# A change to a kernel

A Trainium2 kernel in Tile for eight cores. Each change is traced through the code before it is run; then its result is given, and at the end why.

## The inputs

From the reference program:

~~~python
kernel_name = 'mk_seq_preln_d2_jaxref_r8_a04901'
~~~

The reference program's inputs, by name, type and shape, before any split over the cores:

~~~text
L0_attn_x: bfloat16 [4, 512, 256]
L0_attn_W_q: bfloat16 [256, 256]
L0_attn_W_k: bfloat16 [256, 256]
L0_attn_W_v: bfloat16 [256, 256]
L0_attn_W_o: bfloat16 [256, 256]
L0_ffn_Wr: bfloat16 [256, 12]
L0_ffn_br: bfloat16 [12]
L0_ffn_w1: bfloat16 [12, 256, 640]
L0_ffn_b1: bfloat16 [12, 640]
L0_ffn_w2: bfloat16 [12, 640, 256]
L0_ffn_b2: bfloat16 [12, 256]
L0_ffn_Wp1: bfloat16 [256, 128]
L0_ffn_bp1: bfloat16 [128]
L0_ffn_Wp2: bfloat16 [128, 1]
L0_ffn_bp2: bfloat16 [1]
L1_attn_kv_k: bfloat16 [32, 128, 256]
L1_attn_kv_v: bfloat16 [32, 128, 256]
L1_attn_Wq: bfloat16 [256, 256]
L1_attn_Wo: bfloat16 [256, 256]
L1_ffn_gate_w: bfloat16 [8, 256]
L1_ffn_w_gate: bfloat16 [8, 256, 176]
L1_ffn_w_up: bfloat16 [8, 256, 176]
L1_ffn_w_down: bfloat16 [8, 176, 256]
L1_ffn_shgate_w: bfloat16 [256]
L1_ffn_shw_gate: bfloat16 [256, 352]
L1_ffn_shw_up: bfloat16 [256, 352]
L1_ffn_shw_down: bfloat16 [352, 256]
~~~

## The kernel

This version passes the check below.

~~~python
import numpy as np
import concourse.bass as bass
import concourse.tile as tile
from concourse import mybir
from concourse.masks import make_identity
from contextlib import ExitStack
BF = mybir.dt.bfloat16
HF = mybir.dt.float16
F32 = mybir.dt.float32
I32 = mybir.dt.int32
ACT = mybir.ActivationFunctionType
OP = mybir.AluOpType
AX = mybir.AxisListType
GROUP = [list(range(8))]
NH = 1760
NT = 14
def input_shard_spec():
    return {"L0_attn_x": ("core_a", None, None)}
def kernel(tc, ins, outs):
    nc = tc.nc
    PE, V, A, G = nc.tensor, nc.vector, nc.scalar, nc.gpsimd
    ins = {k: v[tuple(slice(None) for _ in v.shape)] for k, v in ins.items()}
    x = ins["L0_attn_x"]
    out = outs[0][:, :, :]
    with ExitStack() as es:
        pf = es.enter_context(tc.psum_pool(name="pf", bufs=1))
        F = lambda s, d, n: pf.tile(s, d, name=n, tag="f", bufs=1)
        const = es.enter_context(tc.sbuf_pool(name="const", bufs=1))
        wp = es.enter_context(tc.sbuf_pool(name="wp", bufs=1))
        act = es.enter_context(tc.sbuf_pool(name="act", bufs=1))
        es2 = es.enter_context(ExitStack())
        early = es2.enter_context(tc.sbuf_pool(name="early", bufs=1))
        sp = es2.enter_context(tc.sbuf_pool(name="a0", bufs=1))
        kvp = es2.enter_context(tc.sbuf_pool(name="kvp", bufs=1))
        A.preload_act_table_set("natural_log_exp_and_others")
        quarter = nc.sync.snap(nc.sync.partition_id() % 4)
        xb = early.tile([128, 4, 2, 256], BF, name="xb")
        xo = x.rearrange("g (c p) d -> c p g d", p=128)
        for j in range(4):
            idx = quarter if j == 0 else nc.sync.snap((quarter + j) % 4)
            nc.sync.dma_start(out=xb[:, j, :, :], in_=xo[bass.ds(idx, 1)].rearrange("o p g d -> p (o g) d"))
        def load(name, shape, src, eng=nc.sync, dtype=BF, pool=None):
            t = (pool or wp).tile(shape, dtype, name=name)
            eng.dma_start(out=t[:], in_=src)
            return t
        kt2 = lambda a: a.rearrange("(k p) e -> p k e", p=128)
        wq = load("wq", [128, 2, 256], kt2(ins["L0_attn_W_q"]), nc.scalar, pool=early)
        wk = load("wk", [128, 2, 256], kt2(ins["L0_attn_W_k"]), nc.scalar, pool=early)
        wv = load("wv", [128, 2, 256], kt2(ins["L0_attn_W_v"]), nc.scalar, pool=early)
        wo = load("wo", [128, 2, 256], kt2(ins["L0_attn_W_o"]), nc.scalar, pool=early)
        kf = ins["L1_attn_kv_k"].rearrange("n b d -> (n b) d").rearrange("(p t) d -> p t d", t=32)
        vf = ins["L1_attn_kv_v"].rearrange("n b d -> (n b) d").rearrange("(p t) d -> p t d", t=32)
        kraw, vraw, w1, w2, bulk = [None] * 8, [None] * 8, [None] * 12, [None] * 12, []
        SYNC = mybir.DependencyInfo(mybir.DependencyClass.Sync, mybir.DependencyReason.DATA)
        def big(out_, in_):
            d = nc.sync.dma_start(out=out_, in_=in_)
            if len(bulk) >= 3:
                tc.add_manual_dep(d.ins, bulk[-3].ins.name, SYNC)
            if held:
                tc.add_manual_dep(d.ins, held.pop().ins.name, SYNC)
            bulk.append(d)
        held = []
        def hold(inst):
            held[:] = [inst]
        def load_kv(dst, src, c):
            t = kvp.tile([128, 4, 256], BF, name="kv", tag="kv", bufs=8)
            big(t[:], src[:, c * 4:(c + 1) * 4, :])
            dst[c] = t
        def load_w(e):
            w1[e] = wp.tile([128, 2, 640], BF, name=f"w1_{e}")
            big(w1[e][:], kt2(ins["L0_ffn_w1"][e]))
            w2[e] = wp.tile([128, 5, 256], BF, name=f"w2_{e}")
            big(w2[e][:], ins["L0_ffn_w2"][e].rearrange("(t p) h -> p t h", p=128))
        wr = load("wr", [128, 2, 12], kt2(ins["L0_ffn_Wr"]), nc.scalar)
        br = load("br", [1, 12], ins["L0_ffn_br"].rearrange("(o e) -> o e", o=1), nc.scalar)
        b1 = load("b1", [60, 128], ins["L0_ffn_b1"].rearrange("e (t p) -> (e t) p", p=128), nc.scalar)
        for c in range(4):
            load_kv(kraw, kf, c)
        for e in range(5):
            load_w(e)
        for e in range(5, 10):
            load_w(e)
        b2 = load("b2", [12, 256], ins["L0_ffn_b2"])
        wp1 = load("wp1", [128, 2, 128], kt2(ins["L0_ffn_Wp1"]))
        bp1 = load("bp1", [1, 128], ins["L0_ffn_bp1"].rearrange("(o p) -> o p", o=1))
        wp2 = load("wp2", [1, 128], ins["L0_ffn_Wp2"].rearrange("p o -> o p"))
        bp2 = load("bp2", [1, 1], ins["L0_ffn_bp2"].rearrange("(p o) -> p o", o=1))
        wq1 = load("wq1", [128, 2, 256], kt2(ins["L1_attn_Wq"]), pool=early)
        wo1 = load("wo1", [128, 2, 256], kt2(ins["L1_attn_Wo"]), pool=early)
        gw = load("gw", [8, 256], ins["L1_ffn_gate_w"], pool=early)
        shg = load("shg", [1, 256], ins["L1_ffn_shgate_w"].rearrange("(o d) -> o d", o=1), pool=early)
        idf = const.tile([128, 128], F32, name="idf")
        make_identity(nc, idf[:])
        idb = const.tile([128, 128], BF, name="idb")
        G.tensor_copy(idb[:], idf[:])
        idh = const.tile([128, 128], HF, name="idh")
        idi = G.tensor_copy(idh[:], idf[:])
        onesf = const.tile([128, 128], F32, name="onesf")
        V.memset(onesf[:], 1.0)
        epst = const.tile([128, 1], F32, name="epst")
        V.memset(epst[:], 1e-5)
        parm = const.tile([128, 2], F32, name="parm")
        V.reduce_sum(parm[:], idf[:].rearrange("p (a b d) -> p b a d", b=2, d=16), axis=AX.XY)
        sel9f = const.tile([9, NT * 128], BF, name="sel9f")
        vp = wp.tile([128, 32, 16, 32], BF, name="vp")
        with tc.issue_after(idi.ins):
            G.memset(sel9f[:], 1.0)
            G.affine_select(out=sel9f[:, 0:1408].rearrange("k (e i) -> k e i", e=8), in_=sel9f[:, 0:1408].rearrange("k (e i) -> k e i", e=8),
                            compare_op=OP.is_equal, fill=0.0, base=0, pattern=[[-1, 8], [0, 176]], channel_multiplier=1)
            G.affine_select(out=sel9f[:, 1408:1792], in_=sel9f[:, 1408:1792],
                            compare_op=OP.is_equal, fill=0.0, base=-8, pattern=[[0, 384]], channel_multiplier=1)
            for c in range(4):
                G.memset(vp[:, c * 8:(c + 1) * 8, :, 16:32], 1.0)
        def rstd(var, n, pool, nm):
            ln = pool.tile([128, n, 1], F32, name=f"ln{nm}")
            A.activation(ln[:], var, ACT.Ln, bias=epst[:])
            rs = pool.tile([128, n, 1], F32, name=f"rs{nm}")
            ex = A.activation(rs[:], ln[:], ACT.Exp, scale=-0.5)
            return rs, ex
        def ln_stats(xs, pool, nm):
            n = len(xs)
            mv = pool.tile([128, n, 2], F32, name=f"mv{nm}")
            for i, xx in enumerate(xs):
                st = pool.tile([128, 6], F32, name=f"st{nm}{i}")
                V.bn_stats(st[:], xx)
                V.bn_aggr(mv[:, i, :], st[:])
            return mv
        def ln_apply(xs, outs_, mv, pool, nm, act_from=99):
            n = len(xs)
            rs, ex = rstd(mv[:, :, 1:2], n, pool, nm)
            if act_from < n:
                nb = pool.tile([128, n, 1], F32, name=f"nb{nm}")
                V.scalar_tensor_tensor(nb[:], mv[:, :, 0:1], -1.0, rs[:], OP.mult, OP.mult)
            for i, xx in enumerate(xs):
                if i < act_from:
                    V.tensor_scalar(outs_[i], xx, mv[:, i, 0:1], rs[:, i, :], OP.subtract, OP.mult)
                else:
                    A.activation(outs_[i], xx, ACT.Identity, bias=nb[:, i, :], scale=rs[:, i, :])
            return ex
        kT1 = act.tile([128, 2, 4096], BF, name="kT1")
        mine8 = act.tile([8, 128], F32, name="mine8")
        wp2b = act.tile([128, 128], F32, name="wp2b")
        thr = act.tile([128, 1], F32, name="thr")
        vbase = nc.vector.snap((nc.vector.partition_id() // 4) * 4)
        x1 = act.tile([128, 2, 256], F32, name="x1")
        x2 = act.tile([128, 2, 256], F32, name="x2")
        acc = act.tile([128, 2, 256], F32, name="acc")
        xTb = act.tile([128, 2, 2, 128], HF, name="xTb")
        mwf = act.tile([128, 2, 12], F32, name="mwf")
        mwT = act.tile([12, 2, 128], HF, name="mwT")
        qe = act.tile([128, 2, 2, 2, 128], HF, name="qe")
        b1T = act.tile([128, 60], F32, name="b1T")
        wqT = act.tile([128, 2, 256], BF, name="wqT")
        woT = act.tile([128, 2, 256], BF, name="woT")
        g9 = act.tile([128, 2, 9], F32, name="g9")
        wp1f = act.tile([128, 2, 128], F32, name="wp1f")
        on = act.tile([128, 2, 256], HF, name="on")
        def moe_up(g, ph):
            hrs = [act.tile([128, 5, 128], HF, name="hr", tag="hr", bufs=12) for _ in range(12)]
            jobs = []
            for q in range(3):
                jobs += [[(e, t) for t in range(4)] for e in range(4 * q, 4 * q + 4)] + [[(e, 4) for e in range(4 * q, 4 * q + 4)]]
            for job in jobs:
                hp = ph([128, 4, 128], F32, "hp")
                for i, (e, t) in enumerate(job):
                    for k in range(2):
                        PE.matmul(hp[:, i, :], w1[e][:, k, t * 128:(t + 1) * 128], xTb[:, g, k, :], start=(k == 0), stop=(k == 1))
                for i, (e, t) in enumerate(job):
                    bb = b1T[:, e * 5 + t:e * 5 + t + 1]
                    if i % 2 == 0:
                        A.activation(hrs[e][:, t, :], hp[:, i, :], ACT.Relu, bias=bb)
                    else:
                        V.tensor_scalar(hrs[e][:, t, :], hp[:, i, :], bb, 0.0, OP.add, OP.max)
            return hrs
        def moe_down(g, hrs, py):
            for e in range(12):
                yp = py([128, 256], F32, "yp")
                for t in range(5):
                    PE.matmul(yp[:], hrs[e][:, t, :], w2[e][:, t, :], start=(t == 0), stop=(t == 4))
                if e == 0:
                    V.tensor_scalar(acc[:, g, :], yp[:], mwf[:, g, e:e + 1], None, OP.mult)
                else:
                    V.scalar_tensor_tensor(acc[:, g, :], yp[:], mwf[:, g, e:e + 1], acc[:, g, :], OP.mult, OP.add)
                if e == 6:
                    bp = py([128, 256], F32, "bp")
                    PE.matmul(bp[:], mwT[:, g, :], b2[:], start=True, stop=True)
                    V.tensor_add(acc[:, g, :], bp[:], acc[:, g, :])
        def moe(g, ph, py):
            def relu(hr, t, src, e):
                bb = b1T[:, e * 5 + t:e * 5 + t + 1]
                V.tensor_scalar(hr[:, t, :], src, bb, 0.0, OP.add, OP.max)
            def up(dst, e, t):
                for k in range(2):
                    PE.matmul(dst, w1[e][:, k, t * 128:(t + 1) * 128], xTb[:, g, k, :], start=(k == 0), stop=(k == 1))
            def scale_add(src, e):
                if e == 0:
                    V.tensor_scalar(acc[:, g, :], src, mwf[:, g, e:e + 1], None, OP.mult)
                else:
                    V.scalar_tensor_tensor(acc[:, g, :], src, mwf[:, g, e:e + 1], acc[:, g, :], OP.mult, OP.add)
            prev = None
            for e in range(13):
                if e < 12:
                    hr = act.tile([128, 5, 128], HF, name="hr", tag="hr", bufs=12)
                    hp = ph([128, 4, 128], F32, "hp")
                    for t in range(4):
                        up(hp[:, t, :], e, t)
                    yield
                    for t in range(4):
                        relu(hr, t, hp[:, t, :], e)
                    yield
                yp = py([128, 512], F32, "yp")
                if e < 12:
                    up(yp[:, 256:384], e, 4)
                if prev is not None:
                    for t in range(5):
                        PE.matmul(yp[:, 0:256], prev[:, t, :], w2[e - 1][:, t, :], start=(t == 0), stop=(t == 4))
                if e == 12:
                    PE.matmul(yp[:, 256:512], mwT[:, g, :], b2[:], start=True, stop=True)
                yield
                if e < 12:
                    relu(hr, 4, yp[:, 256:384], e)
                if prev is not None:
                    scale_add(yp[:, 0:256], e - 1)
                if e == 12:
                    V.tensor_add(acc[:, g, :], yp[:, 256:512], acc[:, g, :])
                prev = hr
                yield
        gate_mm = []
        def gate_q(g, pt_, sp, idle):
            pT = pt_([128, 2], F32, "pT")
            for k in range(2):
                PE.matmul(pT[:, k:k + 1], acc[:, g, k * 128:(k + 1) * 128], onesf[:, 0:1], start=True, stop=True)
            yield
            pTs = sp.tile([128, 2], F32, name=f"pTs{g}")
            V.tensor_scalar(pTs[:], pT[:], 1.0 / 512.0, None, OP.mult)
            yield
            z1 = pt_([1, 128], F32, "z1")
            for k in range(2):
                PE.matmul(z1[:], pTs[:, k:k + 1], wp1f[:, k, :], start=(k == 0), stop=(k == 1))
            yield
            zm = sp.tile([1, 128], F32, name=f"zm{g}")
            V.scalar_tensor_tensor(zm[:], bp1[:], 0.25, z1[:], OP.mult, OP.add)
            yield
            zall = sp.tile([8, 128], F32, name=f"zall{g}")
            with tc.collective(replica_groups=GROUP, shared_outs=[zall[:]], sems=1) as cc:
                (recv,) = cc.sems
                cc.remote_dma_broadcast_einops(zall[:], zm[:], remote_sem=recv, repeat="R p f -> S (R p) f")
                cc.wait_inc(recv, 16, acquire=[zall[:]])
            xs = sp.tile([128, 256], F32, name=f"xs{g}")
            V.tensor_add(xs[:], acc[:, g, :], x1[:, g, :])
            for _ in range(idle):
                yield
            zb = pt_([128, 128], F32, "zb")
            gate_mm.append(PE.matmul(zb[:], mine8[:], zall[:], start=True, stop=True))
            yield
            zs = sp.tile([128, 128], F32, name=f"zs{g}")
            gp = sp.tile([128, 1], F32, name=f"gp{g}")
            V.scalar_tensor_tensor(zs[:], zb[:], 0.0, wp2b[:], OP.max, OP.mult, accum_out=gp[:])
            V.tensor_scalar(gp[:], gp[:], thr[:], -0.8, OP.is_gt, OP.mult)
            V.scalar_tensor_tensor(x2[:, g, :], acc[:, g, :], gp[:], xs[:], OP.mult, OP.add)
            mv = ln_stats([x2[:, g, :]], sp, f"c{g}")
            yield
            yield
            xn2 = sp.tile([128, 256], HF, name=f"xn2{g}")
            ln_apply([x2[:, g, :]], [xn2[:]], mv, sp, f"c{g}")
            yield
            tp = pt_([128, 2, 128], HF, "tpx")
            for k in range(2):
                PE.transpose(tp[:, k, :], xn2[:, k * 128:(k + 1) * 128], idh[:])
            yield
            xT2 = sp.tile([128, 2, 128], HF, name=f"xT2{g}")
            V.tensor_copy(xT2[:], tp[:])
            yield
            qp = pt_([128, 2, 128], F32, "qp")
            for hf in range(2):
                for k in range(2):
                    PE.matmul(qp[:, hf, :], wqT[:, k, hf * 128:(hf + 1) * 128], xT2[:, k, :], start=(k == 0), stop=(k == 1))
            yield
            V.tensor_scalar(qe[:, g, :, 0, :], qp[:], parm[:, 0:1], None, OP.mult)
            if g == 0:
                A.activation(qe[:, g, :, 1, :], qp[:], ACT.Copy, scale=parm[:, 1:2])
            else:
                V.tensor_scalar(qe[:, g, :, 1, :], qp[:], parm[:, 1:2], None, OP.mult)
            yield
        def ffn(g, ph, sp, tail):
            tp = ph([128, 2, 128], HF, "tpo")
            for k in range(2):
                PE.transpose(tp[:, k, :], on[:, g, k * 128:(k + 1) * 128], idh[:])
            yield
            onT = sp.tile([128, 2, 128], HF, name="onT")
            V.tensor_copy(onT[:], tp[:])
            yield
            xp = ph([128, 256], F32, "xp")
            for k in range(2):
                PE.matmul(xp[:], onT[:, k, :], woT[:, k, :], start=(k == 0), stop=(k == 1))
            yield
            x3 = sp.tile([128, 256], F32, name="x3")
            V.tensor_add(x3[:], xp[:], x2[:, g, :])
            mv = ln_stats([x3[:]], sp, "d")
            yield
            yield
            xn3 = sp.tile([128, 256], F32, name="xn3")
            ex = ln_apply([x3[:]], [xn3[:]], mv, sp, "d")
            yield
            tp = ph([128, 2, 128], F32, "tpf")
            for k in range(2):
                PE.transpose(tp[:, k, :], xn3[:, k * 128:(k + 1) * 128], idf[:])
            yield
            xTb3 = sp.tile([128, 2, 128], HF, name="xTb3")
            xTf = sp.tile([128, 2, 128], F32, name="xTf")
            V.tensor_copy(xTf[:], tp[:])
            V.tensor_copy(xTb3[:], tp[:])
            yield
            lp = ph([128, 9], F32, "lp")
            for k in range(2):
                PE.matmul(lp[:], xTf[:, k, :], g9[:, k, :], start=(k == 0), stop=(k == 1))
            yield
            lg = sp.tile([128, 9], F32, name="lg")
            V.tensor_copy(lg[:], lp[:])
            m8 = sp.tile([128, 8], F32, name="m8")
            V.max(m8[:], lg[:, 0:8])
            nm = sp.tile([128, 1], F32, name="nm")
            V.tensor_scalar(nm[:], m8[:, 0:1], -1.0, None, OP.mult)
            cf = sp.tile([128, 8], F32, name="cf")
            V.tensor_scalar(cf[:], lg[:, 0:8], m8[:, 1:2], None, OP.is_ge)
            yield
            yield
            ex = sp.tile([128, 8], F32, name="ex")
            exi = A.activation(ex[:], lg[:, 0:8], ACT.Exp, bias=nm[:])
            if tail:
                with tc.issue_after(exi.ins):
                    A.preload_act_table_set("silu_and_others")
            sg = sp.tile([128, 1], F32, name="sg")
            A.activation(sg[:], lg[:, 8:9], ACT.Tanh, scale=0.5)
            s2 = sp.tile([128, 1], F32, name="s2")
            V.scalar_tensor_tensor(cf[:], ex[:], 1.0, cf[:], OP.mult, OP.mult, accum_out=s2[:])
            V.reciprocal(s2[:], s2[:])
            cmb = sp.tile([128, 9], HF, name="cmb")
            w = 1.0 if tail else 0.5
            V.tensor_scalar(cmb[:, 0:8], cf[:], s2[:], w, OP.mult, OP.mult)
            V.tensor_scalar(cmb[:, 8:9], sg[:], 0.5 * w, 0.5 * w, OP.mult, OP.add)
            yield
            ctp = ph([9, 128], HF, "ctp")
            PE.transpose(ctp[:], cmb[:], idh[:])
            yield
            cT = sp.tile([9, 128], HF, name="cT")
            V.tensor_copy(cT[:], ctp[:])
            yield
            cbs = sp.tile([128, NT, 128], HF, name="cbs")
            for c in range(4):
                n = min(4, NT - c * 4)
                cb = ph([128, n, 128], F32, "cb")
                for i in range(n):
                    PE.matmul(cb[:, i, :], sel9f[:, (c * 4 + i) * 128:(c * 4 + i + 1) * 128], cT[:], start=True, stop=True)
                yield
                V.tensor_copy(cbs[:, c * 4:c * 4 + n, :], cb[:])
                yield
            h3 = sp.tile([128, NT, 128], HF, name="h3")
            step = 2 if tail else 1
            for t0 in range(0, NT, step):
                gu = ph([128, 2, step, 128], F32, "gu")
                rs = [128 if t0 + i < 13 else 96 for i in range(step)]
                for i in range(step):
                    t = t0 + i
                    cs = slice(t * 128, t * 128 + rs[i])
                    for k in range(2):
                        PE.matmul(gu[0:rs[i], 0, i, :], wg[:, k, cs], xTb3[:, k, :], start=(k == 0), stop=(k == 1))
                    for k in range(2):
                        PE.matmul(gu[0:rs[i], 1, i, :], wu[:, k, cs], xTb3[:, k, :], start=(k == 0), stop=(k == 1))
                yield
                parts = [(0, step, rs[0])] if len(set(rs)) == 1 else [(0, 1, 128), (1, 2, 96)]
                for a, b, r in parts:
                    sl = slice(t0 + a, t0 + b)
                    th_ = sp.tile([128, 2, 128], HF, name="th", tag="th", bufs=7)
                    if tail:
                        A.activation(th_[0:r, a:b, :], gu[0:r, 0, a:b, :], ACT.Silu)
                        V.tensor_mul(h3[0:r, sl, :], th_[0:r, a:b, :], gu[0:r, 1, a:b, :])
                    else:
                        A.activation(th_[0:r, a:b, :], gu[0:r, 0, a:b, :], ACT.Tanh, scale=0.5)
                        h1 = sp.tile([128, 2, 128], HF, name="h1", tag="h1", bufs=2)
                        V.scalar_tensor_tensor(h1[0:r, a:b, :], th_[0:r, a:b, :], 1.0, gu[0:r, 0, a:b, :], OP.add, OP.mult)
                        V.tensor_mul(h3[0:r, sl, :], h1[0:r, a:b, :], gu[0:r, 1, a:b, :])
                    V.tensor_mul(h3[0:r, sl, :], h3[0:r, sl, :], cbs[0:r, sl, :])
                yield
            yo = ph([128, 256], F32, "yo")
            for t in range(NT):
                r = 128 if t < 13 else 96
                PE.matmul(yo[:], h3[0:r, t, :], wd[0:r, t, :], start=(t == 0), stop=(t == NT - 1))
                if t in (4, 9):
                    yield
                    yield
            yield
            x4 = sp.tile([128, 256], BF, name="x4")
            V.tensor_add(x4[:], yo[:], x3[:])
            ev = sp.tile([128, 8, 256], BF, name="ev")
            with tc.collective(replica_groups=GROUP, shared_outs=[ev[:]], sems=1) as cc:
                (recv,) = cc.sems
                cc.remote_dma_broadcast_einops(ev[:], x4[:], remote_sem=recv, repeat="R p f -> S p R f")
                cc.wait_inc(recv, 16, acquire=[ev[:]])
            ov = out.rearrange("(a b) (c p) d -> b p a c d", b=2, p=128)
            for a in range(2):
                nc.sync.dma_start(out=ov[g, :, a], in_=ev[:, a * 4:(a + 1) * 4, :])
            yield
        with tc.psum_pool(name="pre", bufs=1) as ps:
            T = lambda shape, dt, name: ps.tile(shape, dt, name=name, tag="t", bufs=2)
            M = lambda shape, dt, name: ps.tile(shape, dt, name=name, tag="m", bufs=3)
            K = lambda shape, dt, name: ps.tile(shape, dt, name=name, tag="k", bufs=2)
            xn = sp.tile([128, 2, 4, 256], HF, name="xn")
            for g in range(2):
                xs_ = [xb[:, j, g, :] for j in range(4)]
                mv = ln_stats(xs_, sp, f"a{g}")
                ln_apply(xs_, [xn[:, g, j, :] for j in range(4)], mv, sp, f"a{g}", act_from=2)
            wT = {}
            for nm, w in (("q", wq), ("k", wk), ("v", wv)):
                tp = T([128, 2, 256], BF, "tpw")
                for k in range(2):
                    for e in range(2):
                        PE.transpose(tp[:, e, k * 128:(k + 1) * 128], w[:, k, e * 128:(e + 1) * 128], idb[:])
                wT[nm] = sp.tile([128, 2, 256], BF, name=f"w{nm}T")
                A.copy(wT[nm][:], tp[:])
            wa = sp.tile([128, 2, 256], HF, name="wa")
            wvo = sp.tile([128, 2, 256], HF, name="wvo")
            for dst, l, r in ((wa, wT["q"], wT["k"]), (wvo, wT["v"], wo)):
                mp = M([128, 2, 256], F32, "mpw")
                for d in range(2):
                    for e in range(2):
                        PE.matmul(mp[:, d, :], l[:, e, d * 128:(d + 1) * 128], r[:, e, :], start=(e == 0), stop=(e == 1))
                A.copy(dst[:], mp[:])
            wrf = sp.tile([128, 2, 12], F32, name="wrf")
            brf = sp.tile([1, 12], F32, name="brf")
            brb = sp.tile([128, 12], F32, name="brb")
            st = sp.tile([128, 2, 24], F32, name="stt")
            def ktrans(c):
                for k in range(2):
                    ktp = K([128, 512], BF, "ktp")
                    for j in range(4):
                        PE.transpose(ktp[:, j * 128:(j + 1) * 128], kraw[c][:, j, k * 128:(k + 1) * 128], idb[:])
                    if k == 0 or c < 4:
                        A.copy(kT1[:, k, c * 512:(c + 1) * 512], ktp[:])
                    else:
                        V.tensor_copy(kT1[:, k, c * 512:(c + 1) * 512], ktp[:])
            def l0(g):
                xnT = sp.tile([128, 2, 512], HF, name=f"xnT{g}")
                tp = T([128, 2, 4, 128], HF, "tpx")
                for k in range(2):
                    for j in range(4):
                        PE.transpose(tp[:, k, j, :], xn[:, g, j, k * 128:(k + 1) * 128], idh[:])
                V.tensor_copy(xnT[:, 0, :], tp[:, 0, :, :].rearrange("p j t -> p (j t)"))
                A.copy(xnT[:, 1, :], tp[:, 1, :, :].rearrange("p j t -> p (j t)"))
                yield
                qp = M([128, 2, 128], F32, "qp0")
                for d in range(2):
                    for k in range(2):
                        PE.matmul(qp[:, d, :], wa[:, k, d * 128:(d + 1) * 128], xnT[:, k, 0:128], start=(k == 0), stop=(k == 1))
                q2 = sp.tile([128, 2, 128], HF, name=f"q2{g}")
                V.tensor_copy(q2[:], qp[:])
                yield
                s = M([128, 512], F32, "s0")
                for k in range(2):
                    PE.matmul(s[:], q2[:, k, :], xnT[:, k, :], start=(k == 0), stop=(k == 1))
                nmx = sp.tile([128, 1], F32, name=f"nmx{g}")
                V.reduce_max(nmx[:], s[:], axis=AX.X)
                V.tensor_scalar(nmx[:], nmx[:], -1.0 / 16.0, None, OP.mult)
                p0 = sp.tile([128, 4, 128], HF, name=f"p0{g}")
                zz = sp.tile([128, 1], F32, name=f"zz{g}")
                A.activation(p0[:].rearrange("p j t -> p (j t)"), s[:], ACT.Exp, bias=nmx[:], scale=1.0 / 16.0, accum_out=zz[:])
                rz = sp.tile([128, 1], F32, name=f"rz{g}")
                V.reciprocal(rz[:], zz[:])
                yield
                tp = T([128, 4, 128], HF, "tpp")
                for j in range(4):
                    PE.transpose(tp[:, j, :], p0[:, j, :], idh[:])
                pT0 = sp.tile([128, 4, 128], HF, name=f"pT0{g}")
                V.tensor_copy(pT0[:], tp[:])
                yield
                ox = M([128, 2, 128], F32, "ox")
                for d in range(2):
                    for j in range(4):
                        PE.matmul(ox[:, d, :], xn[:, g, j, d * 128:(d + 1) * 128], pT0[:, j, :], start=(j == 0), stop=(j == 3))
                oxs = sp.tile([128, 2, 128], HF, name=f"oxs{g}")
                A.copy(oxs[:], ox[:])
                yield
                o0 = M([128, 256], F32, "o0")
                for d in range(2):
                    PE.matmul(o0[:], oxs[:, d, :], wvo[:, d, :], start=(d == 0), stop=(d == 1))
                V.scalar_tensor_tensor(x1[:, g, :], o0[:], rz[:], xb[:, 0, g, :], OP.mult, OP.add)
                yield
                xn1 = sp.tile([128, 256], F32, name=f"xn1{g}")
                mv = ln_stats([x1[:, g, :]], sp, f"b{g}")
                ln_apply([x1[:, g, :]], [xn1[:]], mv, sp, f"b{g}")
                tp = T([128, 2, 128], F32, "tpf")
                for k in range(2):
                    PE.transpose(tp[:, k, :], xn1[:, k * 128:(k + 1) * 128], idf[:])
                xTf = sp.tile([128, 2, 128], F32, name=f"xTf0{g}")
                V.tensor_copy(xTf[:], tp[:])
                A.copy(xTb[:, g, :, :], tp[:])
                yield
                lp = T([128, 12], F32, "lp")
                for k in range(2):
                    PE.matmul(lp[:], xTf[:, k, :], wrf[:, k, :], start=(k == 0), stop=(k == 1))
                lg = sp.tile([128, 12], F32, name=f"lg0{g}")
                V.tensor_add(lg[:], lp[:], brb[:])
                m8 = sp.tile([128, 8], F32, name=f"m80{g}")
                V.max(m8[:], lg[:])
                nm = sp.tile([128, 1], F32, name=f"nm0{g}")
                V.tensor_scalar(nm[:], m8[:, 0:1], -1.0, None, OP.mult)
                ex = sp.tile([128, 12], F32, name=f"ex0{g}")
                z = sp.tile([128, 1], F32, name=f"z0{g}")
                A.activation(ex[:], lg[:], ACT.Exp, bias=nm[:], accum_out=z[:])
                V.tensor_scalar(st[:, g, 12:24], lg[:], m8[:, 2:3], None, OP.is_ge)
                rz2 = sp.tile([128, 1], F32, name=f"rz2{g}")
                V.reciprocal(rz2[:], z[:])
                V.tensor_scalar(ex[:], ex[:], -1.0, None, OP.add)
                sl = sp.tile([128, 12], F32, name=f"sl0{g}")
                A.activation(sl[:], ex[:], ACT.Exp, scale=rz2[:])
                s3 = sp.tile([128, 1], F32, name=f"s3{g}")
                V.scalar_tensor_tensor(st[:, g, 0:12], sl[:], 1.0, st[:, g, 12:24], OP.mult, OP.mult, accum_out=s3[:])
                V.reciprocal(s3[:], s3[:])
                V.tensor_scalar(st[:, g, 0:12], st[:, g, 0:12], s3[:], None, OP.mult)
                yield
            gens = [l0(0), l0(1)]
            step = 0
            live = [0, 1]
            started = [True, False]
            while live:
                for g in list(live):
                    if g == 1 and step < 1:
                        continue
                    try:
                        next(gens[g])
                    except StopIteration:
                        live.remove(g)
                if step == 0:
                    V.tensor_copy(wrf[:], wr[:])
                    V.tensor_copy(brf[:], br[:])
                    bp_ = T([128, 12], F32, "brp")
                    PE.matmul(bp_[:], onesf[0:1, :], brf[:], start=True, stop=True)
                    V.tensor_copy(brb[:], bp_[:])
                if step == 2:
                    btp = T([128, 60], BF, "btp")
                    PE.transpose(btp[:], b1[:], idb[0:60, 0:60])
                    V.tensor_copy(b1T[:], btp[:])
                if step in (2, 4, 6, 7):
                    ktrans((2, 4, 6, 7).index(step))
                step += 1
            sps = T([1, 24], F32, "sps")
            for g in range(2):
                PE.matmul(sps[:], onesf[:, 0:1], st[:, g, :], start=(g == 0), stop=(g == 1))
            mine = sp.tile([1, 24], F32, name="mine")
            every = sp.tile([8, 24], F32, name="every")
            V.tensor_copy(mine[:], sps[:])
            with tc.collective(replica_groups=GROUP, shared_outs=[every[:]], sems=1) as cc:
                (recv,) = cc.sems
                cc.remote_dma_broadcast_einops(every[:], mine[:], remote_sem=recv, repeat="R p f -> S (R p) f")
                cc.wait_inc(recv, 16, acquire=[every[:]])
            wps = T([128, 24], F32, "wps")
            got = PE.matmul(wps[:], onesf[0:8, :], every[:], start=True, stop=True)
            hold(got)
            for e in range(10, 12):
                load_w(e)
            for c in range(4, 8):
                load_kv(kraw, kf, c)
            for c in range(4):
                load_kv(vraw, vf, c)
            hrs = moe_up(0, M)
            web = sp.tile([128, 12], F32, name="web")
            V.tensor_scalar(web[:], wps[:, 12:24], 1.0, None, OP.max)
            V.reciprocal(web[:], web[:])
            V.tensor_mul(web[:], web[:], wps[:, 0:12])
            for g in range(2):
                V.tensor_mul(mwf[:, g, :], st[:, g, 12:24], web[:])
            def vcopy(c):
                G.tensor_copy(vp[:, c * 4:(c + 1) * 4, :, 0:16], vraw[c][:].rearrange("p t (h d) -> p t h d", d=16))
            def prep():
                V.tensor_copy(wp1f[:], wp1[:])
                row = sp.tile([1, 264], F32, name="row")
                V.memset(row[:, 0:8], 0.0)
                V.memset(row[:, bass.ds(vbase, 4)], 1.0)
                V.tensor_copy(row[:, 8:136], wp2[:])
                V.tensor_scalar(row[:, 136:137], bp2[:], -1.0, float(np.log(7.0 / 3.0)), OP.mult, OP.add)
                tp = T([128, 129], F32, "tpg")
                PE.matmul(tp[:], onesf[0:1, :], row[:, 8:137], start=True, stop=True)
                V.tensor_copy(wp2b[:], tp[:, 0:128])
                V.tensor_copy(thr[:], tp[:, 128:129])
                tp = T([8, 128], F32, "tpm")
                PE.matmul(tp[:], row[:, 0:8], onesf[0:1, :], start=True, stop=True)
                V.tensor_copy(mine8[:], tp[:])
                yield
                for c in range(4):
                    vcopy(c)
                for dst, w in ((wqT, wq1), (woT, wo1)):
                    tp = T([128, 2, 256], BF, "tpw1")
                    for jt in range(2):
                        for it in range(2):
                            PE.transpose(tp[:, it, jt * 128:(jt + 1) * 128], w[:, jt, it * 128:(it + 1) * 128], idb[:])
                    V.tensor_copy(dst[:], tp[:])
                    yield
                tp = T([128, 2, 10], BF, "tp9")
                for k in range(2):
                    PE.transpose(tp[:, k, 0:8], gw[:, k * 128:(k + 1) * 128], idb[0:8, 0:8])
                    PE.transpose(tp[:, k, 8:9], shg[:, k * 128:(k + 1) * 128], idb[0:1, 0:1])
                V.tensor_copy(g9[:], tp[:, :, 0:9])
                yield
            mtp = T([12, 2, 128], F32, "mtp")
            for g in range(2):
                PE.transpose(mtp[:, g, :], mwf[:, g, :], idf[:])
            V.tensor_copy(mwT[:], mtp[:])
            moe_down(0, hrs, K)
            for _ in prep():
                pass
            moe_b = moe(1, F, F)
            done = object()
            for n, _ in enumerate(gate_q(0, T, act, 0)):
                if n == 3:
                    for c in range(4, 8):
                        ktrans(c)
                    for _ in range(12):
                        next(moe_b)
                if n == 4:
                    hold(gate_mm[0])
                    for c in range(4, 8):
                        load_kv(vraw, vf, c)
                        vcopy(c)
        es2.close()
        sp = es.enter_context(tc.sbuf_pool(name="a3", bufs=1, reuse_waits="tile"))
        fw = es.enter_context(tc.sbuf_pool(name="fw", bufs=1, reuse_waits="tile"))
        wg = fw.tile([128, 2, NH], BF, name="wg")
        wu = fw.tile([128, 2, NH], BF, name="wu")
        for e in range(8):
            big(wg[:, :, e * 176:(e + 1) * 176], kt2(ins["L1_ffn_w_gate"][e]))
            big(wu[:, :, e * 176:(e + 1) * 176], kt2(ins["L1_ffn_w_up"][e]))
        big(wg[:, :, 1408:], kt2(ins["L1_ffn_shw_gate"]))
        big(wu[:, :, 1408:], kt2(ins["L1_ffn_shw_up"]))
        wd = fw.tile([128, NT, 256], BF, name="wd")
        big(wd[:, 0:11, :], ins["L1_ffn_w_down"].rearrange("e h d -> (e h) d").rearrange("(t p) d -> p t d", p=128))
        big(wd[:, 11:13, :], ins["L1_ffn_shw_down"][0:256].rearrange("(t p) d -> p t d", p=128))
        big(wd[0:96, 13, :], ins["L1_ffn_shw_down"][256:352])
        with tc.psum_pool(name="pS", bufs=1, reuse_waits="tile") as ps, \
                tc.manual_schedule(engines={mybir.EngineType.PE, mybir.EngineType.Activation, mybir.EngineType.DVE}):
            og = {}
            def scores(g, hg, kq):
                hf, par = hg // 2, hg % 2
                s = [ps.tile([128, 2, 512], F32, name="s", tag="s", bufs=3) for _ in range(2)]
                for kk in range(4):
                    kt = kq * 4 + kk
                    for j in range(4):
                        PE.matmul(s[j // 2][:, j % 2, kk * 128:(kk + 1) * 128], kT1[j * 32:(j + 1) * 32, hf, kt * 128:(kt + 1) * 128],
                                  qe[j * 32:(j + 1) * 32, g, hf, par, :], start=True, stop=True, tile_position=(j * 32, 0))
                return s
            def expo(s):
                p = sp.tile([128, 2, 512], BF, name="p", tag="p", bufs=6)
                A.activation(p[:], s[:], ACT.Exp, scale=0.25)
                return p
            def pv(g, hg, kq, p):
                hf, par = hg // 2, hg % 2
                if kq == 0:
                    og[g, hg] = ps.tile([128, 128], F32, name="og", tag="og", bufs=1)
                o = og[g, hg]
                for kk in range(4):
                    kt = kq * 4 + kk
                    for j in range(4):
                        PE.matmul(o[j * 32:(j + 1) * 32, :], vp[:, kt, hf * 8 + 2 * j + par, :], p[j // 2][:, j % 2, kk * 128:(kk + 1) * 128],
                                  start=(kt == 0), stop=(kt == 31), tile_position=(0, j * 32))
            osbs = {}
            def take(g, hg, kq):
                if kq == 7:
                    osbs[hg] = sp.tile([128, 128], F32, name="osb", tag="osb", bufs=4)
                    V.tensor_copy(osbs[hg][:], og[g, hg][:])
            def norm(g, ph, hgs):
                n = len(hgs)
                ot = ph([128, n, 4, 32], F32, "ot")
                for i, hg in enumerate(hgs):
                    PE.transpose(ot[:, i, :, :].rearrange("p h d -> p (h d)"), osbs[hg][:], idf[:])
                yield
                zr = sp.tile([128, 4, 4, 1], F32, name="zr", tag="zr", bufs=2)
                V.reciprocal(zr[:, 0:n], ot[:, :, :, 16:17])
                for i, hg in enumerate(hgs):
                    V.tensor_mul(on[:, g, :].rearrange("p (f j b d) -> p f b j d", f=2, j=4, b=2)[:, hg // 2, hg % 2], ot[:, i, :, 0:16],
                                 zr[:, i].to_broadcast([128, 4, 16]))
                yield
            def filler():
                yield from moe_b
                yield from gate_q(1, F, act, 5)
            def later():
                yield from norm(0, F, (0, 1, 2, 3))
                yield from ffn(0, F, sp, False)
                yield from norm(1, F, (0, 1, 2))
            units = [(g, hg, kq) for g in range(2) for hg in range(4) for kq in range(8)]
            fill = filler()
            s = scores(*units[0])
            p = [expo(s[0]), expo(s[1])]
            for u, unit in enumerate(units):
                if u == 31:
                    for _ in fill:
                        pass
                if u == 32:
                    fill = later()
                if u + 1 < len(units):
                    s = scores(*units[u + 1])
                next(fill, done)
                pv(*unit, p)
                take(*unit)
                if u + 1 < len(units):
                    p = [expo(s[0])]
                    next(fill, done)
                    p.append(expo(s[1]))
                else:
                    for _ in fill:
                        pass
        with tc.psum_pool(name="pt4", bufs=6, reuse_waits="tile") as ps:
            W = lambda s, d, n: ps.tile(s, d, name=n, tag="f4", bufs=6)
            for _ in norm(1, W, (3,)):
                pass
            for _ in ffn(1, W, sp, True):
                pass
~~~

## The check

Each version is built for the chip and then run in the instruction-level simulator with its race detector on. The run must end, and the outputs must be finite and agree with the reference within bounds. A version can fail by a data race, a semaphore race, a deadlock, NaN or inf, wrong values, a read of memory that it has not written, or a refusal by the build. The simulator fills memory that was never written with NaN and refuses most reads of bytes that still belong to an earlier tile. Tile gives a tile its slot at its first write; tiles of one tag take their slots in the order in which the code first writes them, while other ready work may be reordered; a deadlock over slots is found when the kernel is built. The race detector takes semaphore waits and drains, with what follows from them, as order. Queue order serves between TensorE's matmuls and transposes, except in the row-tile case below; on another engine it does not order a compute instruction's write after an earlier compute instruction's read, whatever the distance. It also counts as data races, when nothing orders them, two engines on one PSUM bank and 32-partition quadrant, reads included; two matmuls from different row tiles of one tiling mode into one bank and quadrant; and two Pool instructions in which different Q7 cores both read or both write the same 16 partitions, the cores being counted from each operand's start partition. A wait on an engine's compute instruction covers its earlier compute instructions. Most reads of SBUF or PSUM bytes last written under another tensor's name are refused, padding included.

## Change 1, to the kernel above

~~~diff
--- before.py
+++ after.py
@@ -14,6 +14,7 @@
 GROUP = [list(range(8))]
 NH = 1760
 NT = 14
+Z_MIN, Z_MAX = 1e-25, 1e32
 def input_shard_spec():
     return {"L0_attn_x": ("core_a", None, None)}
 def kernel(tc, ins, outs):
@@ -155,6 +156,7 @@
         g9 = act.tile([128, 2, 9], F32, name="g9")
         wp1f = act.tile([128, 2, 128], F32, name="wp1f")
         on = act.tile([128, 2, 256], HF, name="on")
+        x4 = act.tile([128, 2, 256], BF, name="x4")
         def moe_up(g, ph):
             hrs = [act.tile([128, 5, 128], HF, name="hr", tag="hr", bufs=12) for _ in range(12)]
             jobs = []
@@ -371,7 +373,7 @@
                 parts = [(0, step, rs[0])] if len(set(rs)) == 1 else [(0, 1, 128), (1, 2, 96)]
                 for a, b, r in parts:
                     sl = slice(t0 + a, t0 + b)
-                    th_ = sp.tile([128, 2, 128], HF, name="th", tag="th", bufs=7)
+                    th_ = sp.tile([128, 2, 128], HF, name="th", tag="th", bufs=3)
                     if tail:
                         A.activation(th_[0:r, a:b, :], gu[0:r, 0, a:b, :], ACT.Silu)
                         V.tensor_mul(h3[0:r, sl, :], th_[0:r, a:b, :], gu[0:r, 1, a:b, :])
@@ -390,17 +392,17 @@
                     yield
                     yield
             yield
-            x4 = sp.tile([128, 256], BF, name="x4")
-            V.tensor_add(x4[:], yo[:], x3[:])
+            V.tensor_add(x4[:, g, :], yo[:], x3[:])
+            yield
+        def send(g):
             ev = sp.tile([128, 8, 256], BF, name="ev")
             with tc.collective(replica_groups=GROUP, shared_outs=[ev[:]], sems=1) as cc:
                 (recv,) = cc.sems
-                cc.remote_dma_broadcast_einops(ev[:], x4[:], remote_sem=recv, repeat="R p f -> S p R f")
+                cc.remote_dma_broadcast_einops(ev[:], x4[:, g, :], remote_sem=recv, repeat="R p f -> S p R f")
                 cc.wait_inc(recv, 16, acquire=[ev[:]])
             ov = out.rearrange("(a b) (c p) d -> b p a c d", b=2, p=128)
             for a in range(2):
                 nc.sync.dma_start(out=ov[g, :, a], in_=ev[:, a * 4:(a + 1) * 4, :])
-            yield
         with tc.psum_pool(name="pre", bufs=1) as ps:
             T = lambda shape, dt, name: ps.tile(shape, dt, name=name, tag="t", bufs=2)
             M = lambda shape, dt, name: ps.tile(shape, dt, name=name, tag="m", bufs=3)
@@ -662,6 +664,65 @@
                         PE.matmul(o[j * 32:(j + 1) * 32, :], vp[:, kt, hf * 8 + 2 * j + par, :], p[j // 2][:, j % 2, kk * 128:(kk + 1) * 128],
                                   start=(kt == 0), stop=(kt == 31), tile_position=(0, j * 32))
             osbs = {}
+            okc = sp.tile([128, 2, 2], F32, name="okc")
+            V.memset(okc[:], 0.0)
+            def check(g, zr, hgs):
+                t = sp.tile([128, 16], F32, name="okt", tag="okt", bufs=2)
+                n = 4 * len(hgs)
+                V.tensor_scalar(t[:, 0:n], zr, 1.0 / Z_MAX, None, OP.is_ge)
+                V.scalar_tensor_tensor(t[:, 0:n], zr, 1.0 / Z_MIN, t[:, 0:n], OP.is_le, OP.mult, accum_out=okc[:, g, hgs[-1] // 3:hgs[-1] // 3 + 1] if g else okc[:, 0, 0:1])
+            def unsafe(g, ph):
+                tot = ph([1, 2], F32, "tot")
+                PE.matmul(tot[:], onesf[:, 0:1], okc[:, g, :], start=True, stop=True)
+                yield
+                ts = sp.tile([1, 2], F32, name="ts", tag="ts", bufs=2)
+                c = sp.tile([1, 1], F32, name="tc", tag="tc", bufs=2)
+                V.tensor_scalar(ts[:], tot[:], 1.0, None, OP.mult, OP.add, accum_out=c[:])
+                fl = sp.tile([1, 1], I32, name="fl", tag="fl", bufs=2)
+                V.tensor_scalar(fl[:], c[:], 2047.5, None, OP.is_lt)
+                flags[g] = fl
+                yield
+            flags = {}
+            def exact(g):
+                for hf in range(2):
+                    for par in range(2):
+                        for j in range(4):
+                            h = hf * 8 + 2 * j + par
+                            rows = slice(j * 32, (j + 1) * 32)
+                            def sc(c):
+                                s = F([128, 512], F32, "xs")
+                                PE.matmul(s[:], qe[rows, g, hf, par, :], kT1[rows, hf, c * 512:(c + 1) * 512],
+                                          start=True, stop=True, tile_position=(j * 32, 0))
+                                return s
+                            mx = sp.tile([128, 8], F32, name="xmx", tag="xmx", bufs=1)
+                            for c in range(8):
+                                V.reduce_max(mx[:, c:c + 1], sc(c)[:], axis=AX.X)
+                            nb = sp.tile([128, 1], F32, name="xnb", tag="xnb", bufs=1)
+                            V.reduce_max(nb[:], mx[:], axis=AX.X)
+                            V.tensor_scalar(nb[:], nb[:], -0.25, None, OP.mult)
+                            os_ = sp.tile([128, 17], F32, name="xos", tag="xos", bufs=1)
+                            for c in range(8):
+                                s = sc(c)
+                                p = sp.tile([128, NT, 128], BF, name="cbs")
+                                A.activation(p[:, 0:4, :].rearrange("p a q -> p (a q)"), s[:], ACT.Exp, bias=nb[:], scale=0.25)
+                                tp = F([128, 4, 128], BF, "xt")
+                                for a in range(4):
+                                    PE.transpose(tp[:, a, :], p[:, a, :], idb[:])
+                                pT = sp.tile([128, NT, 128], BF, name="h3")
+                                V.tensor_copy(pT[:, 0:4, :], tp[:])
+                                o = F([128, 17], F32, "xo")
+                                for a in range(4):
+                                    PE.matmul(o[:], pT[:, a, :], vp[:, c * 4 + a, h, 0:17], start=(a == 0), stop=(a == 3))
+                                if c == 0:
+                                    V.tensor_copy(os_[:], o[:])
+                                else:
+                                    V.tensor_add(os_[:], o[:], os_[:])
+                            V.reciprocal(nb[:], os_[:, 16:17])
+                            V.tensor_scalar(on[:, g, h * 16:(h + 1) * 16], os_[:, 0:16], nb[:], None, OP.mult)
+            def redo(g):
+                reg = nc.values_load(flags[g][0:1, 0:1], min_val=0, max_val=1)
+                with tc.If(reg > 0):
+                    exact(g)
             def take(g, hg, kq):
                 if kq == 7:
                     osbs[hg] = sp.tile([128, 128], F32, name="osb", tag="osb", bufs=4)
@@ -674,6 +735,7 @@
                 yield
                 zr = sp.tile([128, 4, 4, 1], F32, name="zr", tag="zr", bufs=2)
                 V.reciprocal(zr[:, 0:n], ot[:, :, :, 16:17])
+                check(g, zr[:, 0:n].rearrange("p a b o -> p (a b o)"), hgs)
                 for i, hg in enumerate(hgs):
                     V.tensor_mul(on[:, g, :].rearrange("p (f j b d) -> p f b j d", f=2, j=4, b=2)[:, hg // 2, hg % 2], ot[:, i, :, 0:16],
                                  zr[:, i].to_broadcast([128, 4, 16]))
@@ -683,7 +745,13 @@
                 yield from gate_q(1, F, act, 5)
             def later():
                 yield from norm(0, F, (0, 1, 2, 3))
+                yield from unsafe(0, F)
+                yield
+                yield
+                redo(0)
                 yield from ffn(0, F, sp, False)
+                send(0)
+                yield
                 yield from norm(1, F, (0, 1, 2))
             units = [(g, hg, kq) for g in range(2) for hg in range(4) for kq in range(8)]
             fill = filler()
@@ -711,5 +779,15 @@
             W = lambda s, d, n: ps.tile(s, d, name=n, tag="f4", bufs=6)
             for _ in norm(1, W, (3,)):
                 pass
+            for _ in unsafe(1, F):
+                pass
             for _ in ffn(1, W, sp, True):
                 pass
+        with tc.psum_pool(name="pt5", bufs=3, reuse_waits="tile") as ps:
+            W = lambda s, d, n: ps.tile(s, d, name=n, tag="f5", bufs=3)
+            reg = nc.values_load(flags[1][0:1, 0:1], min_val=0, max_val=1)
+            with tc.If(reg > 0):
+                exact(1)
+                for _ in ffn(1, W, sp, True):
+                    pass
+        send(1)
~~~

### Trace

1. Hunks in order.
 - `Z_MIN, Z_MAX` are constants.
 - `x4` moves from `sp` into `act` as `[128, 2, 256]` BF, indexed by `g`.
 - `th` goes from 7 slots to 3.
 - `ffn` ends after writing `x4[:, g, :]`. The broadcast, `ev` and the output DMAs move to `send(g)`.
 - New SBUF tiles in `sp`: `okc`, `okt`, `ts`, `tc`, `fl`, `xmx`, `xnb`, `xos`.
 - New functions: `check`, `unsafe`, `exact`, `redo`. They use the one-bank PSUM tag `f` and the SBUF names `cbs` and `h3`.
 - `norm` calls `check`. `later` gains `unsafe(0, F)`, `redo(0)` and `send(0)`.
 - The tail gains `unsafe(1, F)`, pool `pt5` with 3 banks and an `If`, then `send(1)`.

2. SBUF space, first phase (bytes per partition, 32-byte padding).
 - `const` 5184. `wp` 96128, of which w1+w2 61440 and vp 32768.
 - `act` 54624 before, including hr 15360, kT1 16384 and both `gate_q` sets at 3776 each; 55648 with the new `x4`.
 - `early` 11264, `a0` about 26944, `kvp` 16384.
 - Total 211552 against about 208 KiB. It fits by about 1.3 KB.

3. SBUF space, second phase.
 - `const` + `wp` + `act` = 156960, and `fw` = 7040 + 7040 + 7168 = 21248.
 - `a3`: p 12288, ev 4096, cbs and h3 3584 each, osb 2048, th 1536, h1 1024, zr 128, the other ffn tiles 4768, new tiles 32+128+64+64+64+32+32+96 = 512. That makes 33568.
 - Total 211776, which fits. The old sum was 212800, so cutting `th` by 2048 pays for the additions.

4. PSUM. In `pS`, `s` takes 3×2 banks, `og` 1 and `pf` 1, so 8. `pt4` is 6+1 and `pt5` 3+1. In `exact`, `xs` is one full bank, `xt` 1 KiB and `xo` 68 B, all fitting tag `f`.

5. Does `th` with 3 slots deadlock? In `ffn(0)` each trip writes `th_` on ACT, and the `h1` instruction reads it on DVE in the same step. A fourth `th_` waits only for the first one's reader, which is earlier in DVE order. The tail has the same shape with `tensor_mul`. No cycle.

6. `check` counts.
 - g=0: `hgs=(0,1,2,3)`, n=16, `okc[:, 0, 0:1]` receives 16, and column 1 keeps its memset 0.
 - g=1: first `(0,1,2)`, n=12, column 2//3=0; then `(3,)`, n=4, column 3//3=1.
 - The ones matmul sums 128×16 = 2048, and `is_lt 2047.5` gives 0 when safe. Both columns are initialised by `V.memset(okc[:], 0.0)`, so the matmul reads no unwritten byte.
 - `t[:, 0:n]` is written before it is read, and `zr[:, 0:n]` exactly covers the reciprocal's output.

7. `unsafe` operands. `tot` is `[1,2]` in PSUM, with a single PSUM input to the DVE. `accum_out=c` is fp32, and `OP.add` stands as the reducing op with no second scalar. `fl` is int32 in SBUF, written by a comparison that yields 0 or 1. `values_load` thus reads a written integer. `fl` has 2 slots, and `flags[1]` survives until the tail reads it.

8. Do extra yields make `norm(1, (0,1,2))` read wrong `osbs`?
 - `later` starts at u=32: `norm(0)` takes calls 1-2, `unsafe` 3-4, bare yields 5-6, and call 7 does `redo(0)` plus the first `ffn` step.
 - `ffn` has 14+8+28+5+1 = 56 yields, and one more follows `send(0)`. `norm(1)` therefore starts at call 64.
 - Units 32-62 make 62 calls and unit 63 makes one, so it starts in the final drain, after `take(1,3,7)`. All four g=1 `osb` tiles exist in four slots, and the g=0 ones were released by call 1. Correct.

9. State across the `If` at call 7. This is u=35, after `scores(36)` and before `pv(35)`. Live are two `s` tiles, two `p` tiles and the open `og` group. `exact` touches only tag `f` in PSUM. The Trainium skill says `first_mm` clears bits only in its own bank and quadrants, and a 2-byte transpose likewise, so `og` keeps accumulating properly.

10. `exact` row tiles and the single bank. Heads change `tile_position` from (0,0) to (32,0) and so on in the same bank. Between any two, the last `xo` matmul is read by `V.tensor_add`, and slot reuse waits on that read. In a trip c: `xs` → ACT exp → `xt` transposes → DVE copy → `xo` → DVE add. Each tile's reader precedes the next tile's writer in program order, so with manual order there is no slot cycle and no bank conflict.

11. `exact` data.
 - `s` is [query, 512 keys] with keys c*512.., and chunk a transposed matches `vp[:, c*4+a, h, 0:17]`, as `kt` does in `pv`.
 - Head h = hf*8+2j+par matches the `on` layout `(f j b d)`. Column 16 is the ones column. The scale 0.25 and the bias -0.25·max agree.
 - `cbs` and `h3` used as BF have the same byte size as HF, and only columns 0:4 are written and read.

12. The tail. `unsafe(1, F)` follows the second `check`. Inside the `If`, `exact(1)` rewrites `on[:, 1]`, and `ffn(1)` recomputes `x4[:, 1]` from `x2` and weights that remain live. The W tiles number 3 and are each consumed promptly. No collective stands inside either branch, so cores whose flags differ still all meet at `send(0)` and `send(1)`. `send(1)` comes after the `If`, and its source is written on either path by the unconditional first `ffn`.

13. `send` names. `sp` resolves when called to pool `a3`, still open. `ev` has one slot; its second use waits for the first output DMAs, and the collective's `shared_outs` covers the peers. The slice `x4[:, g, :]` is `[128,256]`, matching `p f`.

14. Can SP or Pool hang on the branch? SP's earlier work consists of loads, the `big` ones among them, whose waits reach only pre-branch work. The flag needs only DVE and PE work up to u=34. None of that needs anything after the branch. How the builder treats `tc.If` inside `manual_schedule` is not visible in the printed lines, and no conflict shows in them.

15. Weighing. No certain fault was found. The riskiest new access is the conditional rewrite of `on`/`x4` and the branch under manual ordering. It is closed by the readers (`ffn`, `send`) standing after the `If` in code with tracked tiles. The residual risks are a builder refusal or a cycle around the `If`, and the thin SBUF margin. The forecast is a pass.

Verdict before the run: it passes the check (chance of passing: 71 in 100).

### Result

The version passed the check.

## Why change 1 passed

A near version deadlocked:

~~~text
concourse.bass_interp.DeadlockException: Deadlock detected!
Tile xs_2852 (needed by I-2850, BassTileConditionalBlock from kernel.py::721) is waiting for a slot of tag 's' of pool 'pS' (bufs=3); only 2 of that tag's slots are held (by s_2818, s_2819), but this control-flow block can't start until as many are free as its body uses.
If the tiles on a line above must be live at the same time, raise bufs= for their tag or give some of them another tag.
Core 0, ins I-4772, InstMatmult from kernel.py::290 deadlocked waiting for instruction I-3090, InstTensorScalarPtr from kernel.py::718 to complete in instruction I-4772
[cut]
~~~

From that version to this one (the hunks that bear on the fault; 2 others are left out):

~~~diff
--- before.py
+++ after.py
@@ -684,5 +684,5 @@
                 yield
             flags = {}
-            def exact(g, ph, po):
+            def exact(g):
                 for hf in range(2):
                     for par in range(2):
@@ -691,34 +691,37 @@
                             rows = slice(j * 32, (j + 1) * 32)
                             def sc(c):
-                                s = ph([128, 2, 512], F32, "xs")
-                                for i in range(2):
-                                    PE.matmul(s[:, i, :], qe[rows, g, hf, par, :], kT1[rows, hf, (2 * c + i) * 512:(2 * c + i + 1) * 512],
-                                              start=True, stop=True, tile_position=(j * 32, 0))
+                                s = F([128, 512], F32, "xs")
+                                PE.matmul(s[:], qe[rows, g, hf, par, :], kT1[rows, hf, c * 512:(c + 1) * 512],
+                                          start=True, stop=True, tile_position=(j * 32, 0))
                                 return s
-                            mx = sp.tile([128, 4], F32, name="xmx", tag="xmx", bufs=2)
-                            for c in range(4):
-                                V.reduce_max(mx[:, c:c + 1], sc(c)[:], axis=AX.XY)
-                            nb = sp.tile([128, 1], F32, name="xnb", tag="xnb", bufs=2)
+                            mx = sp.tile([128, 8], F32, name="xmx", tag="xmx", bufs=1)
+                            for c in range(8):
+                                V.reduce_max(mx[:, c:c + 1], sc(c)[:], axis=AX.X)
+                            nb = sp.tile([128, 1], F32, name="xnb", tag="xnb", bufs=1)
                             V.reduce_max(nb[:], mx[:], axis=AX.X)
                             V.tensor_scalar(nb[:], nb[:], -0.25, None, OP.mult)
-                            o = po([128, 17], F32, "xo")
-                            for c in range(4):
+                            os_ = sp.tile([128, 17], F32, name="xos", tag="xos", bufs=1)
+                            for c in range(8):
                                 s = sc(c)
-                                p = sp.tile([128, 8, 128], BF, name="p", tag="p", bufs=6)
-                                A.activation(p[:].rearrange("p a q -> p (a q)"), s[:].rearrange("p i k -> p (i k)"), ACT.Exp, bias=nb[:], scale=0.25)
-                                tp = ph([128, 8, 128], BF, "xt")
-                                for a in range(8):
+                                p = sp.tile([128, NT, 128], BF, name="cbs")
+                                A.activation(p[:, 0:4, :].rearrange("p a q -> p (a q)"), s[:], ACT.Exp, bias=nb[:], scale=0.25)
+                                tp = F([128, 4, 128], BF, "xt")
+                                for a in range(4):
                                     PE.transpose(tp[:, a, :], p[:, a, :], idb[:])
-                                pT = sp.tile([128, 8, 128], BF, name="p", tag="p", bufs=6)
-                                V.tensor_copy(pT[:], tp[:])
-                                for a in range(8):
-                                    PE.matmul(o[:], pT[:, a, :], vp[:, c * 8 + a, h, 0:17], start=(c == 0 and a == 0), stop=(c == 3 and a == 7))
-                            zi = sp.tile([128, 1], F32, name="xzi", tag="xzi", bufs=2)
-                            V.reciprocal(zi[:], o[:, 16:17])
-                            V.tensor_scalar(on[:, g, h * 16:(h + 1) * 16], o[:, 0:16], zi[:], None, OP.mult)
-            def redo(g, ph, po, n):
+                                pT = sp.tile([128, NT, 128], BF, name="h3")
+                                V.tensor_copy(pT[:, 0:4, :], tp[:])
+                                o = F([128, 17], F32, "xo")
+                                for a in range(4):
+                                    PE.matmul(o[:], pT[:, a, :], vp[:, c * 4 + a, h, 0:17], start=(a == 0), stop=(a == 3))
+                                if c == 0:
+                                    V.tensor_copy(os_[:], o[:])
+                                else:
+                                    V.tensor_add(os_[:], o[:], os_[:])
+                            V.reciprocal(nb[:], os_[:, 16:17])
+                            V.tensor_scalar(on[:, g, h * 16:(h + 1) * 16], os_[:, 0:16], nb[:], None, OP.mult)
+            def redo(g):
                 reg = nc.values_load(flags[g][0:1, 0:1], min_val=0, max_val=1)
                 with tc.If(reg > 0):
-                    exact(g, ph, po)
+                    exact(g)
             def take(g, hg, kq):
                 if kq == 7:
@@ -746,5 +749,5 @@
                 yield
                 yield
-                redo(0, lambda s, d, n: ps.tile(s, d, name=n, tag="s", bufs=3), F, 4)
+                redo(0)
                 yield from ffn(0, F, sp, False)
                 send(0)
~~~

The riskiest place is `redo(0)`, called at u=35 after `scores(36)` and before `pv(35)`. There `scores(36)` holds two of the three `s` slots, and their readers, the two `expo` calls, come after the block. The message gives the deciding rule: a control-flow block cannot start until as many slots of a tag are free as its body uses.

The near version passed `lambda ... tag="s", bufs=3` into `exact`, for both `xs` and `xt`. Its message says the block waits for a slot of tag `s` while `s_2818` and `s_2819` hold two. The one free slot was not enough, and the held ones could be freed only by work behind the block.

Here `exact` takes `xs`, `xt` and `xo` from `F`, whose single slot last held `tot`. The `tensor_scalar` that reads `tot` leads to the flag the branch needs, so that slot becomes free without anything behind the block. Inside the body each `F` tile is read before the next is written: `reduce_max`, exp, `tensor_copy`, then `tensor_copy` or `tensor_add`. The partial sum lives in SBUF `xos`, so no `xo` stays open across trips. `p` and `pT` use `cbs` and `h3`, idle until `ffn(0)`, not tag `p`, of which two tiles are live.

On a chip. No chip run of this version is shown, and a pass in the simulator leaves that open.

The trace in hindsight. The forecast was right. Step 9 decided it, by listing two live `s` tiles and noting that `exact` touches only tag `f` in PSUM; step 10 added that each tile is read before the next is written. Neither says that, as the message puts it, a block can't start until as many slots of the tag it waits for are free as its body uses, which is the rule at stake here. Step 14 left `tc.If` inside `manual_schedule` to unseen builder behaviour, and step 15 kept a cycle around the `If` as a doubt; the pass settles that doubt for the build, as well as the thin SBUF margin. The sums 211552, 211776 and 212800 and the 56 yields recount correctly. Step 14 is too narrow where it says that the flag needs only DVE and PE work: the `og` sums behind it also need the `expo` calls on ACT and the `vp` copies on Pool, but all of these come before the block, so its conclusion stands.

To carry over. When a conditional block is put into a manually ordered pipeline, list for each tag its body uses the slots still held at that point by tiles whose readers come after the block, and check that enough remain free for the body.
